# A change to a kernel

A Trainium2 kernel in Tile. Each change is traced through the code before it is run; then its result is given, and at the end why.

## The kernel

This version passes the check below. Lines that stand in the diff are not repeated here, as marked.

~~~python
from contextlib import ExitStack
import concourse.bass as bass
import concourse.tile as tile
from concourse import mybir
from concourse.masks import make_identity
from concourse._compat import with_exitstack
F32 = mybir.dt.float32
BF16 = mybir.dt.bfloat16
AF = mybir.ActivationFunctionType
ALU = mybir.AluOpType
AX = mybir.AxisListType
PSUM = bass.MemoryType.PSUM
DRAM = bass.MemoryType.DRAM
P = 128
H = 512
I = 1024
R = 128
NS = 16
KC = 4
HC = H // P
IC = I // P
NH = 8
HD = 16
LOCAL = 64
E = 8
EI = 128
NEG = -1.0e30
EPS = 1e-5
GB = 2
TG = GB * P
NJ = 4
STEPS = IC * NJ
TICKS = 6
EDGE = P + LOCAL
MID = P + 2 * LOCAL
PAIR = EDGE + MID
PAIRS = (
    ((0, 0, 0, EDGE), (1, EDGE, P - LOCAL, 2 * P + LOCAL)),
    ((2, 0, 2 * P - LOCAL, 3 * P + LOCAL), (3, MID, 3 * P - LOCAL, 4 * P)),
)
class Lane:
    def __init__(self, gen):
        self.gen, self.done = gen, False
        self.step()
    def step(self):
        try:
            self.left, self.need = next(self.gen)
        except StopIteration:
            self.done = True
    def tick(self):
        if self.done:
            return
        self.left -= 1
        if self.left <= 0 and (self.need is None or self.need()):
            self.step()
@with_exitstack
def decoder_layer_kernel(
    ctx: ExitStack,
    tc: tile.TileContext,
    x: bass.AP,
    enc: bass.AP,
    w_inproj: bass.AP,
    conv_w: bass.AP,
    conv_b: bass.AP,
    w_xproj: bass.AP,
    w_dt: bass.AP,
    dt_b: bass.AP,
    a_log: bass.AP,
    d_skip: bass.AP,
    w_outproj: bass.AP,
    w_qk: bass.AP,
    b_qk: bass.AP,
    w_v: bass.AP,
    b_v: bass.AP,
    w_o: bass.AP,
    b_o: bass.AP,
    w_ct: bass.AP,
    b_ct: bass.AP,
    w_rd: bass.AP,
    w_up: bass.AP,
    out: bass.AP,
):
    nc = tc.nc
    n_groups = x.shape[0] // GB
    n_steps = n_groups * STEPS
    def pool(name, bufs, **kw):
        return ctx.enter_context(tc.tile_pool(name=name, bufs=bufs, **kw))
    const = pool("const", 1)
    sb = pool("sb", 1)
    ps_d = pool("ps_d", 1, space=PSUM)
    ps_y = pool("ps_y", 1, space=PSUM)
    ps_a = pool("ps_a", 2, space=PSUM)
    ps_b = pool("ps_b", 1, space=PSUM)
    dram = pool("dram", 4, space=DRAM)
    def work(shape, tag, bufs, name):
        return sb.tile(shape, F32, tag=tag, bufs=bufs, name=name)
    def flat(t):
        return t.rearrange("p a b -> p (a b)")
    xin = {}
    def load_x(g):
        t = work([P, GB, H], "xf", 1, f"xf_{g}")
        for b in range(GB):
            nc.sync.dma_start(out=t[:, b, :], in_=x[g * GB + b])
        xin[g] = t
    load_x(0)
    def load(name, src, shape):
        t = const.tile(shape, F32, tag=name, name=name)
        nc.sync.dma_start(out=t, in_=src)
        return t
    cw = load("cw", conv_w.rearrange("(c p) k -> p c k", p=P), [P, IC, KC])
# ... lines 111 to 127 stand in the diff
    bv = load("bv", b_v, [P, 2])
    wao = load("wao", w_o, [P, 2, P])
    bao = load("bao", b_o.unsqueeze(1), [P, 1])
    wct = load("wct", w_ct, [P, P])
# ... lines 132 to 137 stand in the diff
            nc.gpsimd.memset(t, fill)
        return t
    ident = fixed([P, P], "ident")
# ... lines 141 to 152 stand in the diff
    for c in range(IC):
        nc.vector.tensor_scalar(ddiag[:, c, :], ident, dsk[:, c : c + 1], None, ALU.mult)
    def select(t, op, base, pattern, cm, fill):
        nc.gpsimd.affine_select(
# ... lines 157 to 171 stand in the diff
        m = maskf[:, c0 : c0 + cn]
        select(m, ALU.is_ge, LOCAL - off, [[1, cn]], -1, NEG)
        select(m, ALU.is_ge, LOCAL + off, [[-1, cn]], 1, NEG)
    mask = fixed([P, 2 * EDGE + MID], "mask", dtype=BF16)
    nc.vector.tensor_copy(mask, maskf)
    for r in range(4):
        select(bqk[:, 2:4], ALU.not_equal, -(32 * r + HD), [[0, 2]], 1, 1.0)
    pb = ps_b.tile([P, H], F32, tag="b", name="pb")
    for k in range(2):
        nc.tensor.matmul(
            pb[:, 0:1], wao[:, k, :], bv[:, k : k + 1], start=(k == 0), stop=(k == 1)
        )
    nc.vector.tensor_tensor(bao, bao, pb[:, 0:1], ALU.add)
    rank = fixed([P, E], "rank")
    for e in range(E):
        nc.gpsimd.memset(rank[:, e : e + 1], float(E - e))
    da = []
    for h in range(2):
        t = ps_d.tile([P, 2, GB, P], F32, tag=f"da{h}", name=f"da{h}")
        nc.vector.memset(t, 0.0)
        da.append(t)
# ... lines 193 to 199 stand in the diff
        return (g, *divmod(m, NJ))
# ... lines 201 to 225 stand in the diff
            nc.scalar.activation(
                da[half][:, s, :, 1:], d4[:, c, :, 1:], AF.Exp, scale=acol[:, col : col + 1]
            )
    def scan(k, half):
        if k >= n_steps:
            return
        h = flat(hs[k][:, 2 * half : 2 * half + 2, :])
        nc.vector.tensor_tensor_scan(
            h, da[half].rearrange("p c b t -> p (c b t)"), h, 0.0, ALU.mult, ALU.add
        )
    def by_c(k):
# ... lines 237 to 243 stand in the diff
            nc.tensor.matmul(
                yps[0], ddiag[:, ib, :], u[g, ib // 2][:, ib % 2, :, :].rearrange("p b t -> p (b t)"),
                start=True, stop=False, skip_group_check=True,
# ... lines 247 to 253 stand in the diff
        g, ib, j = where(k)
        if j == NJ - 1:
            y[g, ib] = work([P, TG], "y", 10, f"y_{g}_{ib}")
            nc.vector.tensor_tensor(
                y[g, ib], yps[0], gate[g, ib // 2][:, ib % 2, :], ALU.mult
            )
    held = {"b": False}
    def free_b():
        return not held["b"]
    def take_b(name):
        assert not held["b"]
        held["b"] = True
        return ps_b.tile([P, H], F32, tag="b", name=name)
    def give_b():
        held["b"] = False
    def at(k):
        return lambda: now[0] >= k
    def moments(src, name):
        mv = work([P, GB, 2], "mv", 3, f"mv_{name}")
        for b in range(GB):
            st = work([P, 6], "st", 4, f"st_{name}_{b}")
            nc.vector.bn_stats(st, src[:, b, :])
            nc.vector.bn_aggr(mv[:, b, :], st)
        return mv
    def inv_std(mv, name):
        rs = work([P, GB], "rs", 3, f"rs_{name}")
# ... lines 280 to 301 stand in the diff
    def flat3(t):
        return t.rearrange("p b t -> p (b t)")
    xnT = {}
    def front(g):
        xf = xin.pop(g)
        mv = moments(xf, f"a{g}")
        yield 2, None
        rs = inv_std(mv, f"a{g}")
        yield 3, None
        normalise(xf, xf, mv, rs)
        xnT[g] = work([P, HC, GB, P], "xnT", 2, f"xnT_{g}")
        for b in range(GB):
# ... lines 314 to 320 stand in the diff
            yield 1, free_b
# ... lines 322 to 332 stand in the diff
                nc.scalar.activation(
                    uc[:, s], hin[:, s], AF.Identity, bias=cb[:, c : c + 1],
                    scale=cw[:, c, KC - 1 : KC],
# ... lines 336 to 342 stand in the diff
                        uc[:, s, :, d:], ALU.mult, ALU.add,
                    )
            give_b()
            yield 2, None
# ... lines 347 to 357 stand in the diff
        ps = take_b(f"pbc_{g}")
        for c in range(IC):
            r = 32 * (c % 4)
            nc.tensor.matmul(
                ps[r : r + 32, :TG], wx[:, c, R:], uf(c), start=(c < 4), stop=(c >= 4),
                skip_group_check=True,
            )
        yield 2, None
        bc = work([P, TG], "bc", 1, f"bc_{g}")
        nc.scalar.copy(bc, ps[:, :TG])
        give_b()
        yield 1, free_b
        ps = take_b(f"pts_{g}")
        for c in range(IC):
            nc.tensor.matmul(
                ps[:, :TG], wx[:, c, :R], uf(c), start=(c == 0), stop=(c == IC - 1)
            )
        yield 4, None
# ... lines 376 to 391 stand in the diff
            for s2 in range(0, 4, 2):
                yield 1, free_b
                ps = take_b(f"pz_{g}_{half}_{s2}")
                c2 = 4 * half + s2
                for s in range(2):
                    nc.tensor.matmul(
# ... lines 398 to 456 stand in the diff
    def out_proj(g):
        t = work([P, GB, H], "xr", 2, f"xr_{g}")
        for b in range(GB):
# ... lines 460 to 482 stand in the diff
        ]
        for r in range(4):
            nc.tensor.matmul(
                ps[r // 2][:, r % 2, :PAIR], identb, mask[:, i * EDGE : i * EDGE + PAIR],
                start=True, stop=False,
            )
        for blk, c0, r0, r1 in PAIRS[i]:
            for r in range(4):
                nc.tensor.matmul(
                    ps[r // 2][:, r % 2, c0 : c0 + r1 - r0],
                    left[32 * r : 32 * r + rows, s, blk * P : (blk + 1) * P],
                    right[32 * r : 32 * r + rows, s, r0:r1],
                    start=False, stop=(c0 > 0),
                )
        return ps
    def attend(g, b):
        n = f"{g}_{b}"
        xl = body[g][:, b, :]
        qT = work([P, 2, H], "qT", 1, f"qT_{n}")
        kT = work([P, 2, H], "kT", 1, f"kT_{n}")
        pqk = []
        for a in range(2):
            t = ps_a.tile([P, 2, H], F32, tag="a", name=f"pqk_{n}_{a}")
            for s in range(2):
# ... lines 507 to 513 stand in the diff
                    bias=bqk[:, 2 * a + s : 2 * a + s + 1],
                )
        pv = ps_a.tile([P, 2, H], F32, tag="a", name=f"pv_{n}")
        for k in range(4):
            nc.tensor.matmul(
# ... lines 519 to 525 stand in the diff
        mx = work([P, 4, NH], "mx", 2, f"mx_{n}")
        for s in range(2):
            for i in range(2):
# ... lines 529 to 554 stand in the diff
            pe = {}
# ... lines 556 to 562 stand in the diff
                yield 1, None
            po = ps_a.tile([P, 2, H], F32, tag="a", name=f"po_{n}_{s}")
            for i in range(2):
                for blk, c0, r0, r1 in PAIRS[i]:
                    for r in range(4):
                        nc.tensor.matmul(
                            po[32 * r : 32 * r + 32, 0, r0:r1],
                            va[:, blk, 4 * s + r, :],
# ... lines 571 to 577 stand in the diff
        sums[g, b] = sd
        past.add((g, b))
    def tail(g, b):
        n = f"{g}_{b}"
        o = oT.pop((g, b))
        en = work([P, H], "en", 1, f"en_{n}")
# ... lines 584 to 615 stand in the diff
        tails[g, b] = True
    def experts(g):
        t = xr[g]
        mv = moments(t, f"c{g}")
# ... lines 620 to 659 stand in the diff
        rest, one, two = small("rest"), small("one"), small("two")
        def first_largest(dst, src):
            nc.vector.tensor_reduce(mx, src, AX.X, ALU.max)
            nc.vector.tensor_tensor(dst, src, wide(mx), ALU.is_equal)
            nc.vector.tensor_tensor(
                dst, dst, rank.unsqueeze(1).to_broadcast([P, GB, E]), ALU.mult
            )
            nc.vector.tensor_reduce(mx, dst, AX.X, ALU.max)
            nc.vector.tensor_tensor(dst, dst, wide(mx), ALU.is_equal)
        first_largest(one, wt)
        yield 1, None
        nc.vector.scalar_tensor_tensor(rest, one, -2.0, wt, ALU.mult, ALU.add)
        first_largest(two, rest)
        nc.vector.tensor_tensor(one, one, two, ALU.add)
        nc.vector.tensor_tensor(wt, wt, one, ALU.mult)
        a4 = ac.rearrange("p b (e i) -> p b e i", e=E)
        nc.vector.tensor_tensor(
# ... lines 677 to 714 stand in the diff
        def tick(n=1):
            for _ in range(n):
                for ln in lanes:
                    ln.tick()
        now[0] = -STEPS
# ... lines 720 to 734 stand in the diff
            tick(1)
            if k:
                by_c(k - 1)
            tick(2)
            scan(k, 1)
            decays(k + 1, 1)
            tick(1)
            if k:
                gated(k - 1)
            tick(TICKS - 4)
        late = 0
        while not all(ln.done for ln in lanes):
            now[0] += 1
            tick()
            late += 1
            assert late < 10000
def _laid_out(i):
    import numpy as np
    w_in, b_in = i["L0_xattn_w_in"], i["L0_xattn_b_in"]
    w_qk = np.zeros((P, 2, 2, 4, 32), w_in.dtype)
    w_qk[..., :HD] = w_in[: 2 * P].T.reshape(P, 2, 2, 4, HD)
    b_qk = np.zeros((4, 32, 2, 2), b_in.dtype)
    b_qk[:, :HD] = b_in[: 2 * P].reshape(2, 2, 4, HD).transpose(2, 3, 0, 1)
    w_o = np.zeros((4, 32, 2, P), w_in.dtype)
    w_o[:, :HD] = i["L0_xattn_w_out"].T.reshape(2, 4, HD, P).transpose(1, 2, 0, 3)
    b_v = np.zeros((4, 32, 2), b_in.dtype)
    b_v[:, :HD] = b_in[2 * P :].reshape(2, 4, HD).transpose(1, 2, 0)
    down = i["L0_ffn_down_w"].reshape(EI, H)
# ... lines 763 to 777 stand in the diff
        "b_v": b_v.reshape(P, 2),
        "w_o": w_o.reshape(P, 2, P),
        "b_o": i["L0_xattn_b_out"],
        "w_ct": i["L0_xattn_w_ct"],
        "b_ct": i["L0_xattn_b_ct"],
        "w_rd": np.concatenate([i["L0_ffn_router_w"].T, down.T], axis=1),
        "w_up": i["L0_ffn_up_w"].transpose(0, 2, 1).reshape(EI, H),
    }
def kernel(**inputs):
    import numpy as np
    import concourse.bacc as bacc
    from concourse.bass_utils import run_bass_kernel_spmd
    nc = bacc.Bacc("TRN2", target_bir_lowering=False, num_devices=1)
    arrays, args = {}, []
    for name, a in _laid_out({k: np.asarray(v) for k, v in inputs.items()}).items():
        a = np.ascontiguousarray(a)
        arrays[f"in_{name}"] = a
        args.append(
            nc.dram_tensor(f"in_{name}", a.shape, mybir.dt.from_np(a.dtype), kind="ExternalInput").ap()
        )
    shape = inputs["x"].shape
    args.append(nc.dram_tensor("out_0", shape, F32, kind="ExternalOutput").ap())
    with tile.TileContext(nc) as tc:
        decoder_layer_kernel(tc, *args)
    r = run_bass_kernel_spmd(nc, [arrays], core_ids=[0])
    return r.results[0]["out_0"]
~~~

## The check

Each version is built for the chip and then run in the instruction-level simulator with its race detector on. The run must end, and the outputs must be finite and agree with the reference within bounds. A version can fail by a data race, a semaphore race, a deadlock, NaN or inf, wrong values, a read of memory that it has not written, or a refusal by the build. The simulator fills memory that was never written with NaN and refuses most reads of bytes that still belong to an earlier tile. Tile gives a tile its slot at its first write; tiles of one tag take their slots in the order in which the code first writes them, while other ready work may be reordered; a deadlock over slots is found when the kernel is built. The race detector takes semaphore waits and drains, with what follows from them, as order. Queue order serves between TensorE's matmuls and transposes, except in the row-tile case below; on another engine it does not order a compute instruction's write after an earlier compute instruction's read, whatever the distance. It also counts as data races, when nothing orders them, two engines on one PSUM bank and 32-partition quadrant, reads included; two matmuls from different row tiles of one tiling mode into one bank and quadrant; and two Pool instructions in which different Q7 cores both read or both write the same 16 partitions, the cores being counted from each operand's start partition. A wait on an engine's compute instruction covers its earlier compute instructions. Most reads of SBUF or PSUM bytes last written under another tensor's name are refused, padding included.

## Change 1, to the kernel above

~~~diff
--- before.py
+++ after.py
@@ -111,17 +111,21 @@
     cb = load("cb", conv_b.rearrange("(c p) -> p c", p=P), [P, IC])
     wi = {}
     def load_wi(c):
-        for s in range(2):
-            t = work([P, HC, P], "wi" if c < IC else "wg", 2, f"wi_{c + s}")
-            nc.sync.dma_start(out=t, in_=w_inproj[c + s])
-            wi[c + s] = t
+        t = work([P, 2, HC, P], "wi" if c < IC else "wg", 1, f"wi_{c}")
+        nc.sync.dma_start(out=t, in_=w_inproj[c // 2])
+        wi[c] = t
+    wos = {}
+    def load_wo(c):
+        t = work([P, 2, H], "wo", 2, f"wo_{c}")
+        nc.sync.dma_start(out=t, in_=w_outproj[c // 2])
+        wos[c] = t
     load_wi(0)
+    load_wi(IC)
     wx = load("wx", w_xproj.rearrange("(c p) m -> p c m", p=P), [P, IC, R + 2 * NS])
     wdt = load("wdt", w_dt, [R, I])
     dtb = load("dtb", dt_b.rearrange("(c p) -> p c", p=P), [P, IC])
     acol = load("acol", a_log, [P, STEPS * 4])
     dsk = load("dsk", d_skip.rearrange("(c p) -> p c", p=P), [P, IC])
-    wo = load("wo", w_outproj.rearrange("(c p) h -> p c h", p=P), [P, IC, H])
     wqk = load("wqk", w_qk, [P, 2, 2, P])
     bqk = load("bqk", b_qk, [P, 4])
     wv = load("wv", w_v, [P, P])
@@ -132,6 +136,8 @@
     bct = load("bct", b_ct.unsqueeze(1), [P, 1])
     wrd = load("wrd", w_rd.rearrange("(c p) m -> p c m", p=P), [P, HC, E + EI])
     wup = load("wup", w_up, [EI, H])
+    load_wo(0)
+    load_wo(2)
     def fixed(shape, name, fill=None, dtype=F32):
         t = const.tile(shape, dtype, tag=name, name=name)
         if fill is not None:
@@ -141,12 +147,10 @@
     make_identity(nc, ident)
     ones = fixed([P, 1], "ones", 1.0)
     nhalf = fixed([P, GB], "nhalf", -0.5)
-    for t in (cw.rearrange("p c k -> p (c k)"), cb, flat(wo), wup):
+    for t in (cw.rearrange("p c k -> p (c k)"), cb, dsk, wup):
         nc.vector.tensor_scalar(t, t, 0.5, None, ALU.mult)
     nc.scalar.activation(acol, acol, AF.Exp)
     nc.vector.tensor_scalar(acol, acol, -1.0, None, ALU.mult)
-    nident = fixed([P, P], "nident")
-    nc.vector.tensor_scalar(nident, ident, -1.0, None, ALU.mult)
     identb = fixed([P, P], "identb", dtype=BF16)
     nc.vector.tensor_copy(identb, ident)
     ddiag = fixed([P, IC, P], "ddiag")
@@ -157,15 +161,17 @@
             out=t, in_=t, compare_op=op, fill=fill, base=base, pattern=pattern,
             channel_multiplier=cm,
         )
-    sely = fixed([P, NJ, 32], "sely", 1.0)
-    for j in range(NJ):
-        select(sely[:, j, :], ALU.is_ge, 128 * j, [[-16, 32]], 1, 0.0)
-        select(sely[:, j, :], ALU.is_ge, 15 - 128 * j, [[16, 32]], -1, 0.0)
-    selb = fixed([P, 8, NS], "selb", 0.0)
-    selc = fixed([P, 8, NS], "selc", 0.0)
+    sely = fixed([P, 32], "sely", 0.5)
+    select(sely, ALU.is_ge, 0, [[-4, 32]], 1, 0.0)
+    select(sely, ALU.is_ge, 3, [[4, 32]], -1, 0.0)
+    selb = fixed([P, NJ, 32, 4], "selb", 0.0)
+    selc = fixed([P, NJ, 32, 4], "selc", 0.0)
     for r in range(4):
         for t, off in ((selb, 0), (selc, NS)):
-            select(t, ALU.not_equal, -(32 * r + off), [[0, 8], [-1, NS]], 1, 1.0)
+            for j in range(NJ):
+                select(
+                    t[:, j], ALU.not_equal, -(32 * r + off + 4 * j), [[0, 32], [-1, 4]], 1, 1.0
+                )
     maskf = work([P, 2 * EDGE + MID], "f", 4, "maskf")
     nc.gpsimd.memset(maskf, 0.0)
     for c0, cn, off in ((0, EDGE, 0), (EDGE, MID, LOCAL), (EDGE + MID, EDGE, LOCAL)):
@@ -193,7 +199,7 @@
     va = fixed([P, 4, NH, 32], "va", 0.0)
     nc.gpsimd.memset(va[:, :, :, HD : HD + 1], 1.0)
     u, y, gate, brep, crep, dtd, dud = {}, {}, {}, {}, {}, {}, {}
-    dtr, hs, yps = {}, {}, {}
+    dtr, dur, hs, yps = {}, {}, {}, {}
     now = [0]
     def where(k):
         g, m = divmod(k, STEPS)
@@ -201,25 +207,27 @@
     def loads(k):
         if k >= n_steps:
             return
-        g, ib, j = where(k)
-        dtr[k] = work([P, 4, TG], "dtr", 4, f"dtr_{k}")
-        hs[k] = work([P, 4, TG], "h", 5, f"h_{k}")
-        for t, d in ((dtr[k], dtd), (hs[k], dud)):
-            src = d[g, ib // 4][ib % 4, j].rearrange("i c t -> i (c t)")
+        g, ib, _ = where(k)
+        for lst, d, nm in ((dtr, dtd, "dtr"), (dur, dud, "dur")):
+            t = work([P, 4, TG], nm, 2, f"{nm}_{k}")
+            src = d[g, ib // 4][ib % 4].rearrange("i c t -> i (c t)")
             nc.sync.dma_start(
-                out=flat(t), in_=src.unsqueeze(1).to_broadcast([8, NS, 4 * TG])
-            )
+                out=flat(t), in_=src.unsqueeze(1).to_broadcast([32, 4, 4 * TG])
+            )
+            lst[g, ib] = t
     def by_b(k):
         if k < n_steps:
-            g = where(k)[0]
+            g, ib, j = where(k)
+            hs[k] = work([P, 4, TG], "h", 4, f"h_{k}")
             nc.gpsimd.tensor_tensor(
-                hs[k], hs[k], brep[g].unsqueeze(1).to_broadcast([P, 4, TG]), ALU.mult
+                hs[k], dur[g, ib], brep[g][:, j, :].unsqueeze(1).to_broadcast([P, 4, TG]),
+                ALU.mult,
             )
     def decays(k, half):
         if k >= n_steps:
             return
-        _, ib, j = where(k)
-        d4 = dtr[k].rearrange("p c (b t) -> p c b t", b=GB)
+        g, ib, j = where(k)
+        d4 = dtr[g, ib].rearrange("p c (b t) -> p c b t", b=GB)
         for s in range(2):
             c = 2 * half + s
             col = (ib * NJ + j) * 4 + c
@@ -237,7 +245,7 @@
         g, ib, j = where(k)
         h = hs[k]
         nc.vector.tensor_tensor(
-            h, h, crep[g].unsqueeze(1).to_broadcast([P, 4, TG]), ALU.mult
+            h, h, crep[g][:, j, :].unsqueeze(1).to_broadcast([P, 4, TG]), ALU.mult
         )
         if j == 0:
             yps[0] = ps_y.tile([P, TG], F32, tag="y", name=f"yp_{g}_{ib}")
@@ -247,7 +255,7 @@
             )
         for c in range(4):
             nc.tensor.matmul(
-                yps[0][32 * c : 32 * c + 32, :], sely[:, j, :], h[:, c, :],
+                yps[0][32 * c : 32 * c + 32, :], sely, h[:, c, :],
                 start=False, stop=(j == NJ - 1), skip_group_check=True,
             )
     def gated(k):
@@ -280,22 +288,23 @@
         nc.gpsimd.tensor_scalar(rs, mv[:, :, 1], EPS, None, ALU.add)
         nc.gpsimd.tensor_tensor(rs, rs, nhalf, ALU.pow)
         return rs
+    def normalise1(dst, src, mv, rs, b):
+        nc.vector.tensor_scalar(
+            dst, src[:, b, :], mv[:, b, 0:1], rs[:, b : b + 1], ALU.subtract, ALU.mult
+        )
     def normalise(dst, src, mv, rs):
         for b in range(GB):
-            nc.vector.tensor_scalar(
-                dst[:, b, :], src[:, b, :], mv[:, b, 0:1], rs[:, b : b + 1],
-                ALU.subtract, ALU.mult,
-            )
+            normalise1(dst[:, b, :], src, mv, rs, b)
     def transposes(pt, src):
         for k in range(HC):
             nc.tensor.transpose(pt[:, k * P : (k + 1) * P], src[:, k * P : (k + 1) * P], ident)
     def in_proj(g, c, name):
         ps = take_b(name)
+        w = wi.pop(c)
         for s in range(2):
-            w = wi.pop(c + s)
             for k in range(HC):
                 nc.tensor.matmul(
-                    ps[:, s * TG : (s + 1) * TG], w[:, k, :], flat3(xnT[g][:, k, :, :]),
+                    ps[:, s * TG : (s + 1) * TG], w[:, s, k, :], flat3(xnT[g][:, k, :, :]),
                     start=(k == 0), stop=(k == HC - 1),
                 )
         return ps
@@ -314,7 +323,7 @@
             yield 2, free_b
             pt = take_b(f"pt_{g}_{b}")
             transposes(pt, xf[:, b, :])
-            yield 2, None
+            yield 3, None
             nc.scalar.copy(xnT[g][:, :, b, :], pt.rearrange("p (k t) -> p k t", k=HC))
             give_b()
         for c2 in range(0, IC, 2):
@@ -322,11 +331,12 @@
             ps = in_proj(g, c2, f"pin_{g}_{c2}")
             uc = work([P, 2, GB, P], "u", 7, f"u_{g}_{c2}")
             u[g, c2 // 2] = uc
-            yield 4, None
+            yield 5, None
             if c2 + 2 < IC:
                 load_wi(c2 + 2)
             elif g + 1 < n_groups:
                 load_x(g + 1)
+                load_wi(0)
             hin = ps.rearrange("p (c b t) -> p c b t", c=2, b=GB)
             for s in range(2):
                 c = c2 + s
@@ -336,7 +346,7 @@
                 )
             for s in range(2):
                 c = c2 + s
-                yield 1, None
+                yield (2, 1)[s], None
                 for d in range(1, KC):
                     nc.vector.scalar_tensor_tensor(
                         uc[:, s, :, d:], hin[:, s, :, : P - d], cw[:, c, KC - 1 - d : KC - d],
@@ -347,11 +357,9 @@
             ucf = uc.rearrange("p c b t -> p (c b t)")
             th = work([P, 2 * TG], "f", 4, f"th_{g}_{c2}")
             nc.scalar.activation(th, ucf, AF.Tanh)
-            yield 1, None
+            yield 2, None
             nc.gpsimd.tensor_tensor(th, th, ucf, ALU.mult)
             nc.gpsimd.tensor_tensor(ucf, ucf, th, ALU.add)
-        if g + 1 < n_groups:
-            load_wi(0)
         def uf(c):
             return flat3(u[g, c // 2][:, c % 2, :, :])
         yield 3, free_b
@@ -376,16 +384,19 @@
         ts = work([R, TG], "ts", 1, f"ts_{g}")
         nc.scalar.copy(ts, ps[:, :TG])
         give_b()
-        yield 1, free_b
-        ps = take_b(f"prep_{g}")
-        nc.tensor.matmul(ps[:, :TG], flat(selb), bc, start=True, stop=True)
-        nc.tensor.matmul(ps[:, TG:], flat(selc), bc, start=True, stop=True)
-        yield 2, None
-        brep[g] = work([P, TG], "brep", 2, f"brep_{g}")
-        crep[g] = work([P, TG], "crep", 2, f"crep_{g}")
-        nc.scalar.copy(brep[g], ps[:, :TG])
-        nc.scalar.copy(crep[g], ps[:, TG:])
-        give_b()
+        for sel, lst, nm in ((selb, brep, "brep"), (selc, crep, "crep")):
+            lst[g] = work([P, NJ, TG], nm, 2, f"{nm}_{g}")
+            for j2 in range(0, NJ, 2):
+                yield 1, free_b
+                ps = take_b(f"p{nm}_{g}_{j2}")
+                for j in (j2, j2 + 1):
+                    nc.tensor.matmul(
+                        ps[:, (j - j2) * TG : (j - j2 + 1) * TG], sel[:, j].rearrange("p i n -> p (i n)"),
+                        bc, start=True, stop=True,
+                    )
+                yield 3, None
+                nc.scalar.copy(flat(lst[g][:, j2 : j2 + 2, :]), ps)
+                give_b()
         for half in range(2):
             e = work([P, 4, TG], "f", 4, f"e_{g}_{half}")
             dt = work([P, 4, TG], "f", 4, f"dt_{g}_{half}")
@@ -398,59 +409,61 @@
                         ps[:, s * TG : (s + 1) * TG], wdt[:, (c2 + s) * P : (c2 + s + 1) * P],
                         ts, start=True, stop=True,
                     )
-                yield 2, None
+                yield 3, None
                 for s in range(2):
                     b = dtb[:, c2 + s : c2 + s + 1]
                     z = ps[:, s * TG : (s + 1) * TG]
                     nc.scalar.activation(e[:, s2 + s, :], z, AF.Abs, bias=b)
-                    nc.vector.tensor_scalar(dt[:, s2 + s, :], z, b, 0.0, ALU.add, ALU.max)
+                    nc.scalar.activation(dt[:, s2 + s, :], z, AF.Relu, bias=b)
                 give_b()
             yield 1, None
             nc.scalar.activation(flat(e), flat(e), AF.Exp, scale=-1.0)
-            yield 1, None
+            yield 2, None
             lo = work([P, 4, TG], "f", 4, f"lo_{g}_{half}")
             ln = work([P, 4, TG], "f", 4, f"ln_{g}_{half}")
             nc.scalar.activation(flat(ln), flat(e), AF.Ln, bias=ones)
             nc.vector.tensor_scalar(flat(lo), flat(e), 1.0, -1.0, ALU.add, ALU.add)
             yield 2, None
             nc.gpsimd.tensor_tensor(flat(lo), flat(e), flat(lo), ALU.subtract)
-            yield 3, None
+            yield 4, None
             nc.gpsimd.tensor_tensor(flat(lo), flat(lo), flat(ln), ALU.add)
-            yield 3, None
+            yield 4, None
             nc.gpsimd.tensor_tensor(flat(dt), flat(dt), flat(lo), ALU.add)
-            yield 3, None
+            yield 4, None
             for s in range(2):
                 nc.gpsimd.tensor_tensor(
                     flat(e[:, 2 * s : 2 * s + 2, :]), flat(dt[:, 2 * s : 2 * s + 2, :]),
                     u[g, 2 * half + s].rearrange("p c b t -> p (c b t)"), ALU.mult,
                 )
-            yield 2, None
+            yield 5, None
             for src, dst, nm in ((dt, dtd, "dt"), (e, dud, "du")):
-                d = dram.tile([4, NJ, 8, 4, TG], F32, tag=nm, name=f"{nm}d_{g}_{half}")
+                d = dram.tile([4, 32, 4, TG], F32, tag=nm, name=f"{nm}d_{g}_{half}")
                 for c in range(4):
                     nc.sync.dma_start(
-                        out=d[c].rearrange("j i g t -> g (j i) t"), in_=src[:, c, :]
+                        out=d[c].rearrange("i g t -> g i t"), in_=src[:, c, :]
                     )
                 dst[g, half] = d
     def strand_b():
         for g in range(n_groups):
             yield 1, at((g - 1) * STEPS)
+            print('B front',g,now[0]-32*(g-1))
             yield from front(g)
+            print('B front done',g,now[0]-32*(g-1))
     def strand_c():
         for g in range(n_groups):
             for q in range(IC // 2):
                 k0 = g * STEPS + q * 2 * NJ - 6
                 yield 1, lambda: now[0] >= k0 and g in xnT and ready(g)
-                load_wi(IC + 2 * q)
-                yield 4, free_b
+                yield 1, free_b
                 ps = in_proj(g, IC + 2 * q, f"pg_{g}_{q}")
-                yield 4, None
+                yield 5, None
+                load_wi(IC + (2 * q + 2) % IC)
                 gt = work([P, 2, TG], "gt", 2, f"gt_{g}_{q}")
                 nc.scalar.activation(flat(gt), ps, AF.Tanh, scale=0.5)
                 yield 2, None
                 nc.vector.scalar_tensor_tensor(flat(gt), flat(gt), 1.0, ps, ALU.add, ALU.mult)
                 give_b()
-                gate[g, q] = gt
+                gate[g, q] = gt; print('C gate',g,q,now[0]-32*g-8*q)
     def ready(g):
         return (g, IC // 2 - 1) in u
     xr, body, oT, sums, tails, past = {}, {}, {}, {}, {}, set()
@@ -460,23 +473,26 @@
             nc.sync.dma_start(out=t[:, b, :], in_=x[g * GB + b])
         xr[g] = t
         po = ps_a.tile([P, GB, H], F32, tag="a", name=f"po_{g}")
-        for b in range(GB):
-            for hf in range(2):
-                for c in range(4 * hf, 4 * hf + 4):
+        for c2 in range(0, IC, 2):
+            w = wos.pop(c2)
+            for c in (c2, c2 + 1):
+                for b in range(GB):
                     nc.tensor.matmul(
-                        po[:, b, :], y[g, c][:, b * P : (b + 1) * P], wo[:, c, :],
+                        po[:, b, :], y[g, c][:, b * P : (b + 1) * P], w[:, c - c2, :],
                         start=(c == 0), stop=(c == IC - 1),
                     )
-                yield 4, None
+            yield 5, None
+            load_wo((c2 + 4) % IC)
+        yield 1, None
         nc.vector.tensor_tensor(flat(t), flat(po), flat(t), ALU.add)
         yield 1, None
         mv = moments(t, f"b{g}")
-        yield 2, None
+        yield 3, None
         rs = inv_std(mv, f"b{g}")
-        yield 3, None
+        yield 4, None
         body[g] = work([P, GB, H], "body", 1, f"body_{g}")
         normalise(body[g], t, mv, rs)
-        yield 1, None
+        yield 2, None
     def scores(left, right, rows, s, i, name):
         ps = [
             ps_a.tile([P, 2, H], F32, tag="a", name=f"{name}_{s}_{i}_{rp}") for rp in range(2)
@@ -507,7 +523,7 @@
                 nc.tensor.matmul(t[:, s, :], wqk[:, a, s, :], xl, start=True, stop=True)
             pqk.append(t)
         for a, dst in enumerate((qT, kT)):
-            yield (3, 2)[a], None
+            yield (4, 2)[a], None
             for s in range(2):
                 nc.scalar.activation(
                     dst[:, s, :], pqk[a][:, s, :], AF.Identity,
@@ -519,7 +535,7 @@
                 pv[:, 0, k * P : (k + 1) * P], xl[:, k * P : (k + 1) * P], wv,
                 start=True, stop=True,
             )
-        yield 2, None
+        yield 3, None
         nc.scalar.copy(
             va[:, :, :, 0:HD], pv[:, 0, :].rearrange("p (k h d) -> p k h d", k=4, h=NH)
         )
@@ -529,26 +545,26 @@
                 yield 1, None
                 ps = scores(qT, kT, HD, s, i, f"sq_{n}")
                 for rp in range(2):
-                    yield (2, 1)[rp], None
+                    yield (4, 1)[rp], None
                     for blk, c0, r0, r1 in PAIRS[i]:
                         h0 = 4 * s + 2 * rp
                         nc.vector.tensor_reduce(
                             mx[:, blk, h0 : h0 + 2], ps[rp][:, :, c0 : c0 + r1 - r0],
                             AX.X, ALU.max,
                         )
-        yield 1, None
+        yield 2, None
         pm = ps_a.tile([P, 2, H], F32, tag="a", name=f"pm_{n}")
         for k in range(4):
             nc.tensor.matmul(
-                pm[:NH, 0, k * P : (k + 1) * P], mx[:, k, :], nident, start=True, stop=True
-            )
-        yield 2, None
-        nm = work([NH, H], "nm", 1, f"nm_{n}")
-        nc.scalar.copy(nm, pm[:NH, 0, :])
+                pm[:NH, 0, k * P : (k + 1) * P], mx[:, k, :], ident, start=True, stop=True
+            )
+        yield 2, None
+        nm = work([NH, H], "y2", 1, f"nm_{n}")
+        nc.scalar.activation(nm, pm[:NH, 0, :], AF.Copy, scale=-1.0)
         yield 1, None
         for s in range(2):
             nc.sync.dma_start(out=qT[HD::32, s, :], in_=nm[4 * s : 4 * s + 4, :])
-        yield 4, None
+        yield 5, None
         oT[g, b] = work([P, 2, H], "oT", 1, f"oT_{n}")
         sd = dram.tile([2, 4, H], F32, tag="sd", name=f"sd_{n}")
         for s in range(2):
@@ -556,7 +572,7 @@
             for i in range(2):
                 ps = scores(kT, qT, 32, s, i, f"sk_{n}")
                 for rp in range(2):
-                    yield (2, 1)[rp], None
+                    yield (4, 1)[rp], None
                     t = work([P, 2, PAIR], "pe", 4, f"pe_{n}_{s}_{i}_{rp}")
                     nc.scalar.activation(t, ps[rp][:, :, :PAIR], AF.Exp, scale=0.25)
                     pe[i, rp] = t
@@ -571,7 +587,7 @@
                             pe[i, r // 2][:, r % 2, c0 : c0 + r1 - r0],
                             start=(blk == 0), stop=(blk == 3), skip_group_check=True,
                         )
-            yield 2, None
+            yield 3, None
             nc.scalar.copy(oT[g, b][:, s, :], po[:, 0, :])
             yield 1, None
             nc.sync.dma_start(out=sd[s], in_=oT[g, b][HD::32, s, :])
@@ -584,32 +600,33 @@
         nc.sync.dma_start(out=en, in_=enc[g * GB + b])
         sm = work([P, 32], "sm", 2, f"sm_{n}")
         nc.sync.dma_start(out=sm, in_=sums.pop((g, b)).rearrange("s r (c t) -> (s r c) t", t=32))
-        yield 4, None
+        yield 6, None
         nc.vector.reciprocal(sm, sm)
-        yield 1, None
+        yield 3, None
         rd = dram.tile([2, 4, H], F32, tag="rd", name=f"rd_{n}")
         nc.sync.dma_start(out=rd.rearrange("s r (c t) -> (s r c) t", t=32), in_=sm)
+        yield 6, None
         rc = work([P, 2, H], "rc", 1, f"rc_{n}")
         for r in range(4):
             nc.sync.dma_start(
                 out=rc[32 * r : 32 * r + 32], in_=rd[:, r, :].partition_broadcast(32)
             )
-        yield 6, None
+        yield 9, None
         nc.gpsimd.tensor_tensor(flat(o), flat(o), flat(rc), ALU.mult)
-        yield 3, free_b
+        yield 6, free_b
         pw = take_b(f"pw_{n}")
         for s in range(2):
             nc.tensor.matmul(pw, wao[:, s, :], o[:, s, :], start=(s == 0), stop=(s == 1))
-        yield 2, None
+        yield 4, None
         y2 = work([P, H], "y2", 1, f"y2_{n}")
         nc.scalar.activation(y2, pw, AF.Relu, bias=bao)
         give_b()
-        yield 1, None
+        yield 2, None
         nc.vector.tensor_tensor(y2, y2, en, ALU.mult)
-        yield 1, free_b
+        yield 2, free_b
         pc = take_b(f"pc_{n}")
         nc.tensor.matmul(pc, wct, y2, start=True, stop=True)
-        yield 2, None
+        yield 3, None
         xb = xr[g][:, b, :]
         nc.vector.scalar_tensor_tensor(xb, pc, bct, xb, ALU.add, ALU.add)
         give_b()
@@ -620,40 +637,43 @@
         yield 2, None
         rs = inv_std(mv, f"c{g}")
         yield 3, None
-        xn = work([P, GB, H], "qT", 1, f"xn_{g}")
-        normalise(xn, t, mv, rs)
-        yield 1, None
-        pt = ps_a.tile([P, GB, H], F32, tag="a", name=f"ptc_{g}")
+        plv = work([P, GB, E + EI], "plv", 1, f"plv_{g}")
         for b in range(GB):
-            transposes(pt[:, b, :], xn[:, b, :])
-        yield 2, None
-        xfT = work([P, GB, H], "kT", 1, f"xfT_{g}")
-        nc.scalar.copy(flat(xfT), flat(pt))
-        yield 2, None
-        pl = ps_a.tile([P, GB, H], F32, tag="a", name=f"pl_{g}")
-        plv = pl[:, 0, : GB * (E + EI)].rearrange("p (b m) -> p b m", b=GB)
-        for b in range(GB):
+            xn = work([P, H], "en", 1, f"xn_{g}_{b}")
+            normalise1(xn, t, mv, rs, b)
+            yield 2, free_b
+            pt = take_b(f"ptc_{g}_{b}")
+            transposes(pt, xn)
+            yield 3, None
+            xfT = work([P, H], "y2", 1, f"xfT_{g}_{b}")
+            nc.scalar.copy(xfT, pt)
+            give_b()
+            yield 2, free_b
+            pl = take_b(f"pl_{g}_{b}")
             for k in range(HC):
                 nc.tensor.matmul(
-                    plv[:, b, :], xfT[:, b, k * P : (k + 1) * P], wrd[:, k, :],
+                    pl[:, : E + EI], xfT[:, k * P : (k + 1) * P], wrd[:, k, :],
                     start=(k == 0), stop=(k == HC - 1),
                 )
+            yield 3, None
+            nc.scalar.copy(plv[:, b, :], pl[:, : E + EI])
+            give_b()
         yield 2, None
         def small(nm, last=E):
             shape = [P, GB, last] if last else [P, GB]
             return work(shape, f"r{nm}", 1, f"r{nm}_{g}")
         def wide(t):
             return t.unsqueeze(2).to_broadcast([P, GB, E])
-        ac = work([P, GB, EI], "ac", 1, f"ac_{g}")
-        nc.scalar.activation(ac, plv[:, :, E:], AF.Tanh, scale=0.5)
         mx, sm = small("mx", 0), small("sm", 0)
         wt = small("wt")
         nc.vector.tensor_reduce(mx, plv[:, :, :E], AX.X, ALU.max)
         nc.vector.tensor_tensor(wt, plv[:, :, :E], wide(mx), ALU.subtract)
         yield 1, None
         nc.scalar.activation(wt, wt, AF.Exp)
+        ac = work([P, GB, EI], "ac", 1, f"ac_{g}")
+        nc.scalar.activation(ac, plv[:, :, E:], AF.Tanh, scale=0.5)
+        yield 2, None
         nc.vector.scalar_tensor_tensor(ac, ac, 1.0, plv[:, :, E:], ALU.add, ALU.mult)
-        yield 1, None
         nc.vector.tensor_reduce(sm, wt, AX.X, ALU.add)
         nc.vector.reciprocal(sm, sm)
         nc.vector.tensor_tensor(wt, wt, wide(sm), ALU.mult)
@@ -677,38 +697,45 @@
             a4, a4, wt.unsqueeze(3).to_broadcast([P, GB, E, EI // E]), ALU.mult
         )
         yield 1, None
-        pa = ps_a.tile([P, GB, H], F32, tag="a", name=f"pa_{g}")
+        yield 1, free_b
+        pa = take_b(f"pa_{g}")
         for b in range(GB):
-            nc.tensor.transpose(pa[:, 0, b * P : (b + 1) * P], ac[:, b, :], ident)
-        yield 1, None
+            nc.tensor.transpose(pa[:, b * P : (b + 1) * P], ac[:, b, :], ident)
+        yield 2, None
         aT = work([P, TG], "aT", 1, f"aT_{g}")
-        nc.scalar.copy(aT, pa[:, 0, :TG])
-        yield 1, None
-        pu = ps_a.tile([P, GB, H], F32, tag="a", name=f"pu_{g}")
+        nc.scalar.copy(aT, pa[:, :TG])
+        give_b()
         for b in range(GB):
-            nc.tensor.matmul(pu[:, b, :], aT[:, b * P : (b + 1) * P], wup, start=True, stop=True)
-        yield 2, None
-        nc.vector.tensor_tensor(flat(t), flat(pu), flat(t), ALU.add)
-        yield 1, None
+            yield 2, free_b
+            pu = take_b(f"pu_{g}_{b}")
+            nc.tensor.matmul(pu, aT[:, b * P : (b + 1) * P], wup, start=True, stop=True)
+            yield 3, None
+            nc.vector.tensor_tensor(t[:, b, :], pu, t[:, b, :], ALU.add)
+            give_b()
+        yield 3, None
         for b in range(GB):
             nc.sync.dma_start(out=out[g * GB + b], in_=t[:, b, :])
     def strand_a():
         for g in range(n_groups):
             yield 1, lambda: (g, IC - 1) in y
+            print('A out_proj', g, now[0]-32*g)
             yield from out_proj(g)
-            if g:
-                yield 1, lambda: (g - 1, 1) in tails
-                yield from experts(g - 1)
             for b in range(GB):
                 yield 1, None
+                print('A attend',g,b,now[0]-32*g)
                 yield from attend(g, b)
-        yield 1, lambda: (n_groups - 1, 1) in tails
-        yield from experts(n_groups - 1)
+                print('A attend done',g,b,now[0]-32*g)
     def strand_t():
         for g in range(n_groups):
             for b in range(GB):
                 yield 4, lambda: (g, b) in past
+                print('T tail',g,b,now[0]-32*g)
                 yield from tail(g, b)
+                print('T tail done',g,b,now[0]-32*g)
+            yield 2, None
+            print('X experts', g, now[0]-32*g)
+            yield from experts(g)
+            print('X experts done', g, now[0]-32*g)
     with tc.manual_schedule():
         lanes = [Lane(s()) for s in (strand_c, strand_t, strand_a, strand_b)]
         c_, t_, a_, b_ = lanes
@@ -720,15 +747,16 @@
         while (0, 1) not in dtd:
             tick()
         now[0] = -3
-        for k in range(3):
-            loads(k)
+        loads(0)
+        loads(NJ)
         tick(2)
         by_b(0)
         for h in range(2):
             decays(0, h)
         for k in range(n_steps + 1):
             now[0] = k
-            loads(k + 3)
+            if k % NJ == 0 and k:
+                loads(k + NJ)
             by_b(k + 1)
             scan(k, 0)
             decays(k + 1, 0)
@@ -763,15 +791,15 @@
     return {
         "x": i["x"],
         "enc": i["ctx_2048"],
-        "w_inproj": i["L0_attn_in_proj_w"].reshape(2 * IC, P, HC, P).transpose(0, 3, 2, 1),
+        "w_inproj": i["L0_attn_in_proj_w"].reshape(IC, 2, P, HC, P).transpose(0, 4, 1, 3, 2),
         "conv_w": i["L0_attn_conv_w"].reshape(I, KC),
         "conv_b": i["L0_attn_conv_b"],
         "w_xproj": i["L0_attn_x_proj_w"].T,
         "w_dt": i["L0_attn_dt_proj_w"].T,
         "dt_b": i["L0_attn_dt_proj_b"],
-        "a_log": i["L0_attn_A_log"].reshape(IC, 4, NJ, 8, NS).transpose(3, 4, 0, 2, 1).reshape(P, P),
+        "a_log": i["L0_attn_A_log"].reshape(IC, 4, 32, NJ, 4).transpose(2, 4, 0, 3, 1).reshape(P, P),
         "d_skip": i["L0_attn_D"],
-        "w_outproj": i["L0_attn_out_proj_w"].T,
+        "w_outproj": i["L0_attn_out_proj_w"].T.reshape(IC // 2, 2, P, H).transpose(0, 2, 1, 3),
         "w_qk": w_qk.reshape(P, 2, 2, P),
         "b_qk": b_qk.reshape(P, 4),
         "w_v": w_in[2 * P :].T,
~~~

### Trace

1. Hunks in order.
 - Weights: tag "wi"/"wg" goes from 2 buffers of [P,HC,P] to 1 of [P,2,HC,P]. `wo` becomes tag "wo", 2 buffers, and the 0.5 moves from `wo` to `dsk` and `sely`.
 - `nident` goes. `sely`, `selb` and `selc` get new shapes.
 - `loads` now fills "dtr" and "dur" (2 buffers each) once per `ib`. `by_b` allocates "h" (4 buffers) and reads `dur`.
 - `brep`/`crep` become [P,NJ,TG]. The front gets longer yields, and `dtd` is now [4,32,4,TG].
 - Gate weights are prefetched. `out_proj` loops over c2.
 - `attend`: longer yields, and `nm` moves from its own tag to tag "y2", 1 buffer. `tail`: longer yields.
 - `experts`: moved to strand T, works through `take_b`, `xn` in "en", `xfT` in "y2".
 - Host layouts change. Prints are added.

2. Layouts. With IC=8, `reshape(IC,2,P,HC,P).transpose(0,4,1,3,2)` gives [8,P,2,HC,P], which matches the tile, and `c // 2` reaches 7. `w_outproj` becomes [4,P,2,H]. Partition p = 4i+n. `select(t[:, j]...)` sets 1 where p = 32r+off+4j+n. `sely` picks p from 4i to 4i+3. `a_log` gives (i,n,ib,j,c), and `col = (ib*NJ+j)*4+c` agrees. The DRAM tile `[4,32,4,TG]` is written by "i g t -> g i t" and read broadcast over 4. The 0.5 reaches both terms of `yps`: `ddiag` is built after `dsk` is halved. The values agree.

3. Does `dtr`/`dur` rotation hold? `loads(0)` and `loads(4)` fill both slots. At k=4, `loads(8)` takes the (0,0) slot, whose last readers are `by_b(3)` and `decays(3,·)`, issued at k=2. That closes it. "h": `by_b(k+1)` holds k+1 while k and k-1 are live, three of 4 slots.

4. Weights. `wo_4` is allocated after the matmuls on `wo_0`; `(c2+4)%IC` refills 0 and 2 for the next group. "wi": `load_wi(c2+2)` follows the matmuls of the popped tile. "wg" has the same shape. `out_proj` accumulates b=0 and b=1 in different 2 KiB banks, so the interleaved groups do not clear each other's bits.

5. Space. Growth: brep/crep 4 to 16 KiB (+12), selb/selc +3, dur +8, plv about +1. Loss: dtr -8, h -4, wo -8, sely about -1.9, nm -2, nident -0.5. The net is about zero, so nothing here points to a refusal.

6. Is `dtd[g+1,0]` ready at k=28 of a group? An uncontended front runs 1+2+3+10+52+3+2+1+4+16+30 = 124 ticks against 168. The contended case is counted in step 8 and still fits.

7. Tag "y2" is now first written from two lanes: `nm = work([NH, H], "y2", 1, ...)` in strand A, and `y2` and `xfT` in strand T. Can one lane's first write fall inside the other's live range?
 - In `attend`, yields before the write of `nm` are 4+2, 3, 4×(1+4+1), 2, 2 = 37. The whole `attend` is 37+1+5+2×16 = 75 ticks.
 - In `tail`, yields before `pw` are 6+3+6+9+6 = 30. `y2` is written at 34, multiplied at 36, and read by the `pc` matmul at 38, later if b is held.
 - `past.add((g, b))` and the following `yield 1, None` happen in one step of A. On the next tick T starts `tail(g,0)` and A starts `attend(g,1)`. Both start on tick S.
 - So `y2` lives from S+34 to at least S+38 and `nm` is first written at S+37. Only a delay of `pw` by five ticks or more would separate them.

8. Does `held["b"]` give that delay? Group 0 in ticks:
 - `gated(31)` runs in k=32 after 196 ticks. `out_proj` starts at 197, `attend(0,0)` at 229, `past` is set at 304, and S = 305. `pw` is wanted at 335.
 - With a third group, B starts `front(2)` at 193. Strand C takes b at 209–216, 254–261 and 304–311. B's in-projections take b at 216, 229, 242 and 261. `pbc` is at 276, `pts` at 279, and the brep/crep blocks run 284–299. Half 0 takes b at 300–303 and 311–314, and its DRAM stores issue at 336, before the 360 that `loads(64)` needs. B next wants b at 337.
 - At 335 b is therefore free. T takes `pw`, writes `y2` at 339 and gives b back. B takes `pz` at 339, and its readers `AF.Abs` and `AF.Relu` come at 342. T gets `pc` at 343.
 - A writes `nm` at 342, between the write of `y2` (339) and its last read (343).

9. Can the instructions still finish? `nm` needs the only "y2" slot, which is released only after the `pc` matmul reads `y2`. The write of `nm` is a ScalarE activation. Lane order is c, t, a, b, so on tick 342 it precedes B's `AF.Abs`/`AF.Relu` on the same queue. The Trainium skill's PSUM page says that ScalarE's queue is strict FIFO. `pc` needs the single "b" slot of `ps_b`, last read by those two activations. So `nm` waits for `pc`, `pc` waits for Abs/Relu, and they sit behind `nm`. That is a closed cycle under `tc.manual_schedule()`.

10. Does it depend on the group count? With fewer groups B would be idle and the PSUM edge, and with it this cycle, would be missing. The print leaves the batch size out. Where a slot request cannot be satisfied in the given order, the build reports a deadlock.

11. Remaining places. "en" is used by strand T only, one tile after another. In `experts`, `xfT` in "y2" has a live range of at least two ticks that strand A's `nm` may also hit. "y" with 10 buffers: A's cycle is about 32+2×76 = 184 ticks against 192, so y slots are released in time. `AF.Copy` with scale -1 replaces `nident` and is legal. The prints do nothing on the chip.

12. Weighing. Layouts, rotations and space close. The shared one-buffer tag "y2" does not: counted ticks put `nm` inside the live range of `y2` in the first overlap of `tail(0,0)` with `attend(0,1)`, and the waits form a cycle. The forecast is a deadlock over slots, found when the kernel is built. The remaining doubt is in the tick count and the unseen batch size.

Verdict before the run: it deadlocks (chance of passing: 20 in 100).

### Result

The version deadlocked.

~~~text
DeadlockException: Deadlock detected!
Tile nm_0_1_2326 (needed by I-2327, InstActivation from kernel.py::563) is waiting for a slot of tag 'y2' of pool 'sb' (bufs=1); all of that tag's slots are held by y2_0_0_2310.
Tile pc_0_0_2337 (needed by I-2338, InstMatmult from kernel.py::628) is waiting for a slot of tag 'b' of pool 'ps_b' (bufs=1); all of that tag's slots are held by pz_2_1_0_2312.
If the tiles on a line above must be live at the same time, raise bufs= for their tag or give some of them another tag.
  line 828, in kernel: with tile.TileContext(nc) as tc:
~~~

## Trying a fix

Steps 7 to 9 found it: nm_0_1_2326 waits for the one "y2" slot, held by y2_0_0_2310; its release needs pc_0_0_2337, whose "b" slot pz_2_1_0_2312 keeps. A repair takes `nm` out of strand T's tag; strand A's own "pe" serves without new space.

~~~diff
--- before.py
+++ after.py
@@ -560,5 +560,5 @@
             )
         yield 2, None
-        nm = work([NH, H], "y2", 1, f"nm_{n}")
+        nm = work([NH, H], "pe", 4, f"nm_{n}")
         nc.scalar.activation(nm, pm[:NH, 0, :], AF.Copy, scale=-1.0)
         yield 1, None
~~~

Only strand T then writes "y2", one tile after another, so the ScalarE copy into `nm` no longer waits for `pc`. The "pe" tiles of an earlier `attend` have had their matmuls issued before `nm`, and the DMA into `qT` frees its slot before the fourth `t` of the same pass needs it. The 2 KiB of `nm` fit in a 3.5 KiB slot, so space is unchanged. A hidden fault in values or another tag remains possible. Chance of passing: 83 in 100.

The patched version passed the check.

The run confirms that moving `nm` out of "y2" removes the deadlock, in the simulator and the build; the patched version was not run on a chip. The patch cures the fault: strand T alone still uses "y2". `nm` now holds one of four "pe" slots until its DMAs into `qT` end.

## Why change 1 failed

A first write waits until a slot of its tag is free; the message shows that rule. Under `tc.manual_schedule()` a wait is safe only if the release does not depend on work queued behind the waiting write. Before the change `nm` had its own tag, `work([NH, H], "nm", 1, ...)`, so no tile of strand T could hold its slot.

On a chip. The build stops while the instructions are being ordered, so no program exists and nothing reaches a chip.

The trace in hindsight. The forecast was right, by the real cause. Steps 7 to 9 decided it. The message does not print step 9's link through `AF.Abs` and `AF.Relu`; the printed lane order supports it.

Step 5 is false in "sely about -1.9": [P,NJ,32] to [P,32] in fp32 is 512 to 128 bytes, a loss of 0.375 KiB, so the listed items net about +1.2 KiB.

Step 10 is a guess about fewer groups (not run); `pz_2_1_0` settles that a third group exists.

To carry over. When a tile of one hand-scheduled strand moves to a tag used by another, count the ticks of the first writes and last reads. Where a first write falls while every slot of the tag is held, check whether the release it waits for depends on work queued behind that write, be it through another slot, as the "b" slot here, or through data.
